# A change to a kernel

A Trainium2 kernel in raw Bass. Each change is traced through the code before it is run; then its result is given, and at the end why.

## The inputs

From the reference program:

~~~python
kernel_name = 'mk_prb_d2_jaxref_r4_2d12f4'
~~~

The reference program's inputs, by name, type and shape:

~~~text
L0_attn_x: float32 [1, 2048, 512]
L0_attn_Wqkv: float32 [512, 1536]
L0_attn_bqkv: float32 [1536]
L0_attn_Wo: float32 [512, 512]
L0_attn_bo: float32 [512]
L0_ffn_Wg: float32 [2, 512]
L0_ffn_W0a: float32 [1024, 512]
L0_ffn_b0a: float32 [1024]
L0_ffn_W0b: float32 [512, 1024]
L0_ffn_b0b: float32 [512]
L0_ffn_W1a: float32 [1024, 512]
L0_ffn_b1a: float32 [1024]
L0_ffn_W1b: float32 [512, 1024]
L0_ffn_b1b: float32 [512]
L1_attn_log_decay: float32 [16]
L1_attn_Wq: float32 [512, 512]
L1_attn_Wk: float32 [512, 512]
L1_attn_Wv: float32 [512, 512]
L1_attn_Wo: float32 [512, 512]
L1_attn_Wg1: float32 [512, 32]
L1_attn_Wg2: float32 [32, 512]
L1_attn_norm_w: float32 [512]
L1_ffn_w1: float32 [1408, 512]
L1_ffn_w2: float32 [1408, 512]
L1_ffn_w3: float32 [512, 1408]
~~~

## The kernel

This version passes the check below. Parts that the changes do not touch are left out, as marked.

~~~python
from contextlib import ExitStack
import numpy as np
import concourse.bass as bass
from concourse import mybir
F32 = mybir.dt.float32
F32R = mybir.dt.float32r
BF16 = mybir.dt.bfloat16
U32, I32 = mybir.dt.uint32, mybir.dt.int32
ALU = mybir.AluOpType
ACT = mybir.ActivationFunctionType
AX = mybir.AxisListType
P = 128
T = 2048
D = 512
KT = D // P
CH = 512
NCH = T // CH
# ... lines 18 to 20 left out
TT = CH // P
QT = T // P
NT = QT + 1
# ... lines 24 to 28 left out
NEG = -1e30
class Stage:
# ... lines 31 to 38 left out
    def sb(self, name, shape, dt=F32):
        return self.stack.enter_context(self.nc.sbuf_tensor(f"{self.name}_{name}", shape, dt))
    def ps(self, name, shape):
        return self.stack.enter_context(self.nc.psum_tensor(f"{self.name}_{name}", shape, F32))
    def sem(self, name):
        self.sems.append(self.nc.alloc_semaphore(f"{self.name}_{name}"))
        return self.sems[-1]
# ... lines 46 to 49 left out
        self.eng, self.sem, self.base, self.n = eng, sem, base, 0
# ... lines 51 to 57 left out
def chunk_loop(eng):
    with eng.Fori(0, NCH // 2) as r:
        for par in range(2):
            yield r, par, r * 2 + par
# ... lines 62 to 70 left out
    def __init__(self, st, width, pieces, depth=4, stage=None):
# ... lines 72 to 102 left out
class Quantizer:
# ... lines 104 to 114 left out
    def run(self, pool):
# ... lines 116 to 124 left out
        def add(acc, x):
            step(pool.tensor_tensor(acc, acc, x, ALU.add))
        def fold(buf, n):
            while n > 1:
                add(buf[:, 0:n // 2], buf[:, n - n // 2:n])
# ... lines 130 to 135 left out
        for j, (w_d, q_d, sums_d) in enumerate(self.weights):
            load(w_d, 0)
            load(w_d, 1)
            for k in range(self.PIECES):
# ... lines 140 to 142 left out
                else:
                    magnitude(self.raw[k % 2][:], self.raw[k % 2][:])
                    add(self.below[:], self.raw[k % 2][:])
# ... lines 146 to 152 left out
            pool.dma_start(self.total[:], sums_d.rearrange("(a p) -> a p", a=1).to_broadcast([P, P])
# ... lines 154 to 156 left out
            for i, half in enumerate((0.5, -0.5)):
                pool.tensor_scalar(self.thr[:, i:i + 1], self.total[:, 0:1], 1.0 / (D * GH), 1e-8, ALU.mult, ALU.add
# ... lines 159 to 188 left out
def newton_step(dve, chain, out, tmp, var, eps):
    chain.link(dve.tensor_tensor(tmp, out, out, ALU.mult))
    chain.link(dve.scalar_tensor_tensor(out=tmp, in0=var, scalar=eps, in1=tmp, op0=ALU.add, op1=ALU.mult))
    chain.link(dve.tensor_scalar(tmp, tmp, -0.5, 1.5, ALU.mult, ALU.add))
    chain.link(dve.tensor_tensor(out, out, tmp, ALU.mult))
class TokenNorm:
    LINKS = 5
    def __init__(self, st, x, xh, xl, ident, turned_out, eps, raw=None):
        self.raw = x if raw is None else raw
        self.x, self.xh, self.xl, self.ident, self.out, self.eps = x, xh, xl, ident, turned_out, eps
# ... lines 199 to 229 left out
    def turn(self, pe, c):
        if c:
            pe.wait_ge(self.xl_ready, c * KT)
        for t in range(TT):
            pe.wait_ge(self.normed, c * TT + t + 1)
            for k in range(KT):
                ins = pe.transpose(self.out[:, k, t * P:(t + 1) * P], self.x[c % 2][:, t, k * P:(k + 1) * P], self.ident)
# ... lines 237 to 245 left out
class Early:
    def __init__(self, st):
        self.wah, self.wbh = st.sb("wah", [P, 2, KT * FH], F32R), st.sb("wbh", [P, 2, KT * FH], F32R)
        self.cst = st.sb("cst", [P, 3, P])
        self.ident, self.neg_q, self.neg_k = (st.sb(n, [P, P], BF16) for n in ("ident", "neg_q", "neg_k"))
# ... lines 251 to 268 left out
def normed_qkv_stage(nc, early, w_d, bqk_d, bv_d, x_d, cst_d, wg_d, diff, xn_d, qh_d, ql_d, kh_d, kl_d, v_d, alibi):
    NQK, NP = 2 * KT, 2 * KT + TT
    STATS_AT, ROOT_AT, NORM_AT, GATES_AT, TURN_AT, HIGH_AT, LOW_AT = 0, 1, 2, 4, 5, 6, 7
    with Stage(nc, "qkv") as st:
# ... lines 273 to 276 left out
        ident, eps = early.cst[:, 0, :], st.sb("eps", [P, 1])
# ... lines 278 to 297 left out
        norm = TokenNorm(st, x, xh, xl, ident, turned, eps)
# ... lines 299 to 301 left out
        def _(sp):
# ... lines 303 to 310 left out
            sp.dma_start(early.cst[:], cst_d).then_inc(ident_in, 16)
# ... lines 312 to 393 left out
        def _(dve):
# ... lines 395 to 402 left out
            def gates(c):
                for t in range(TT):
# ... lines 405 to 408 left out
                    dve.tensor_tensor_reduce(out=product[:], in0=x[c % 2][:, t, :], in1=wg[:, 0, :], scale=1.0, scalar=0.0,
                                             op0=ALU.mult, op1=ALU.add, accum_out=diff[:, n:n + 1]).then_inc(gated, 1)
# ... lines 411 to 416 left out
            for i, t in enumerate((early.ident, early.neg_q, early.neg_k)):
                dve.tensor_copy(t[:], early.cst[:, i, :]).then_inc(bf_ready, 1)
# ... lines 419 to 423 left out
            for c in range(NCH):
                for m in range(NP):
                    dve.wait_ge(made, c * NP + m + 1)
                    if m < NQK:
# ... lines 428 to 430 left out
                        dve.tensor_scalar(full[:, m % 4, :], acc[:, m % 4, :], bqk[:, m:m + 1],
                                          float(HD) ** -0.5 if m < KT else 1.0,
                                          ALU.add, ALU.mult).then_inc(taken, 1)
                        if m:
                            low(n - 1)
                    else:
# ... lines 437 to 441 left out
                        dve.tensor_tensor(vb[:, t, :], acc[:, m % 4, :], bv[:], ALU.add).then_inc(taken, 1)
# ... lines 443 to 463 left out
MAIN = [(c, kt) for c in range(NCH) for kt in range(TT * (c + 1))]
UNITS = [(t, g) for t in range(QT) for g in range(t // TT + 1)]
NS = len(MAIN)
NPAIR = NH // 2
CHUNK_END = [sum(TT * (b + 1) for b in range(c + 1)) for c in range(NCH)]
LEAD, FIRST_LEAD = 28, 20
MAX_LAG, STORE_LAG, FETCH_LAG, FETCH_BEFORE = 2, 2, 8, 3
def main_span(c, kt):
    off = max(kt - TT * c, 0) * P
    return off, min(off, CH - 2 * P)
# ... lines 474 to 476 left out
def units_ahead(g):
    return min(FIRST_LEAD + 3 * (g // 2), g + LEAD, NPAIR * NS)
def step_of_unit(v):
    return -1 if v < FIRST_LEAD else next(g for g in range(0, NPAIR * NS, 2) if units_ahead(g + 2) > v)
def first_step_of(n):
    return n // NCH * NS + (CHUNK_END[n % NCH - 1] if n % NCH else 0)
def last_unit_of(n):
    return n // NCH * NS + CHUNK_END[n % NCH] - 1
class Route:
    def __init__(self, st):
        self.diff = st.sb("diff", [P, QT])
        self.idx, self.take = st.sb("idx", [P, NT], U32), st.sb("take", [P, NT], U32)
        self.f0, self.f1, self.expert = st.sb("f0", [P, NT]), st.sb("f1", [P, NT]), st.sb("expert", [P, NT], I32)
class Router:
    PAD, PARTS = 16, 5
    def __init__(self, st, rt, room, cst_d, ids_d, dump_d, idx_d, out):
        self.rt, self.cst_d, self.ids_d, self.dump_d, self.idx_d, self.out = rt, cst_d, ids_d, dump_d, idx_d, out
        cst, work = room
        self.cst = cst[:, 0:2 * P + NT + QT]
        self.tri, self.ones = cst[:, 0:P], cst[:, P:2 * P]
        self.starts, self.token = cst[:, 2 * P:2 * P + NT], cst[:, 2 * P + NT:2 * P + NT + QT]
        n = self.PARTS * (self.PAD + QT)
        self.counts_all = work[:, 0:n]
        self.counts = work[:, 0:n].rearrange("p (a b) -> p a b", a=self.PARTS)
        self.rank, self.place = work[:, n:n + NT], work[:, n + NT:n + NT + QT]
        self.base = work[:, n + 2 * NT:n + 2 * NT + 1]
        self.ids, self.pos = st.sb("ids", [P, QT], U32), st.sb("pos", [P, QT], U32)
        self.cst_in, self.ids_in = st.sem("route_cst_in"), st.sem("route_ids_in")
        self.cleared, self.counted = st.sem("route_cleared"), st.sem("route_counted")
        self.ranked, self.rank_taken = st.sem("route_ranked"), st.sem("route_rank_taken")
        self.step, self.placed = st.sem("route_step"), st.sem("route_placed")
        self.filled, self.scattered, self.idx_in = st.sem("route_filled"), st.sem("route_scattered"), st.sem("route_idx_in")
    def load(self, eng):
        eng.dma_start(self.cst, self.cst_d).then_inc(self.cst_in, 16)
        eng.dma_start(self.ids[:], self.ids_d).then_inc(self.ids_in, 16)
    def count(self, dve):
        pad = self.PAD
        dve.memset(self.counts_all, 0.0).then_inc(self.cleared, 1)
        dve.wait_ge(self.cleared, 1)
        chain = Chain(dve, self.counted, 0)
        chain.link(dve.tensor_scalar(self.counts[:, 0, pad:], self.rt.diff[:], 0.0, None, ALU.is_ge))
        for i in range(self.PARTS - 1):
            shift = 2 ** i
            chain.link(dve.tensor_tensor(self.counts[:, i + 1, pad:], self.counts[:, i, pad:],
                                         self.counts[:, i, pad - shift:pad + QT - shift], ALU.add))
        assert chain.n == self.PARTS
    def ranks(self, pe):
        pad = self.PAD
        pe.wait_ge(self.cst_in, 16)
        pe.wait_ge(self.counted, self.PARTS)
        pe.matmul(self.out[:, 0:QT], self.tri, self.counts[:, 0, pad:], start=True, stop=False)
        pe.matmul(self.out[:, 0:QT], self.ones, self.counts[:, 4, pad - 1:pad - 1 + QT], start=False, stop=True)
        pe.matmul(self.out[:, QT:NT], self.ones, self.counts[:, 4, pad + QT - 1:pad + QT], start=True, stop=True
                  ).then_inc(self.ranked, 1)
    def places(self, dve):
        rt, first = self.rt, self.counts[:, 0, self.PAD:]
        dve.wait_ge(self.ranked, 1)
        dve.tensor_copy(self.rank, self.out[:, 0:NT]).then_inc(self.rank_taken, 1)
        dve.wait_ge(self.rank_taken, 1)
        rank = self.rank[:, 0:QT]
        chain = Chain(dve, self.step, 0)
        chain.link(dve.tensor_scalar(rt.f0[:], self.starts, self.rank[:, QT:NT], None, ALU.is_lt))
        chain.link(dve.tensor_scalar(rt.f1[:], rt.f0[:], -1.0, 1.0, ALU.mult, ALU.add))
        chain.link(dve.tensor_copy(rt.expert[:], rt.f1[:]))
        chain.link(dve.tensor_reduce(self.base, rt.f0[:], AX.X, ALU.add))
        chain.link(dve.tensor_scalar(self.base, self.base, float(P), None, ALU.mult))
        chain.link(dve.tensor_tensor(self.place, self.token, rank, ALU.subtract))
        chain.link(dve.tensor_scalar(self.place, self.place, self.base, None, ALU.add))
        chain.link(dve.tensor_tensor(rank, rank, self.place, ALU.subtract))
        chain.link(dve.tensor_scalar(rank, rank, -1.0, None, ALU.add))
        chain.link(dve.tensor_tensor(rank, rank, first, ALU.mult))
        chain.link(dve.tensor_tensor(self.place, self.place, rank, ALU.add))
        dve.tensor_copy(self.pos[:], self.place).then_inc(self.placed, 1)
    def store(self, pool):
        by_place = self.idx_d.rearrange("(j p) a -> p (j a)", p=P)
        pool.wait_ge(self.ids_in, 16)
        pool.dma_start(self.idx_d, self.dump_d).then_inc(self.filled, 16)
        pool.wait_ge(self.filled, 16)
        pool.wait_ge(self.placed, 1)
        for t in range(QT):
            pool.indirect_dma_start(self.idx_d, bass.IndirectOffsetOnAxis(ap=self.pos[:, t:t + 1], axis=0),
                                    self.ids[:, t:t + 1], None).then_inc(self.scattered, 16)
        pool.wait_ge(self.scattered, QT * 16)
        pool.dma_start(self.rt.idx[:], by_place, allow_slow_non_contiguous=True).then_inc(self.idx_in, 16)
        pool.wait_ge(self.idx_in, 16)
def attention_stage(nc, early, aq_d, ak_d, qh_d, ql_d, kh_d, kl_d, v_d, rows_d, att_d, sum_d, rt, route_d, w, ahead, ternary):
    with Stage(nc, "att") as st:
        cst, ident, neg_q, neg_k = early.cst, early.ident, early.neg_q, early.neg_k
        qs, ks = ([Early.operands(t) for t in pair] for pair in ((w.wah, w.wal), (w.wbh, w.wbl)))
        vs = [st.sb(f"vs{i}", [P, QT, 4 * HD]) for i in range(2)]
        probs = st.sb("probs", [P, 4, 2, CH])
        maxes = st.sb("maxes", [P, 2, QT, NCH])
        negmax = st.sb("negmax", [P, 2, TT])
        turned = st.sb("turned", [P, P])
        split = turned[:].rearrange("p (t a h) -> p a h t", t=TT, h=2)[:, 0:2]
        rows = [st.sb(f"rows{i}", [P, TT, HD]) for i in range(2)]
        att = st.sb("att", [P, 2, CH])
        scores = st.ps("scores", [P, 2, 2, CH])
        unit = st.ps("unit", [P, 2, CH])
        outp = st.ps("outp", [P, 2, CH])
        turned_set, ones_set = st.sem("turned_set"), st.sem("ones_set")
        pair_in = [st.sem(f"pair_in{i}") for i in range(2)]
        v_in, row_in, rows_stored = ([st.sem(f"{n}{i}") for i in range(2)] for n in ("v_in", "row_in", "rows_stored"))
# ... lines 580 to 585 stand in the diff
        SPLIT_FROM, SPLIT_EVERY = 25, 3
        NG, NN = NPAIR * NS, NPAIR * NCH
# ... lines 588 to 593 stand in the diff
            eng.dma_start(vs[p % 2][:, :, HD:3 * HD], v_d[:, p * 2 * HD:(p + 1) * 2 * HD].rearrange(
                "(t p) d -> p t d", p=P)).then_inc(v_in[p % 2], 16)
        @block.sync
        def _(sp):
            def queries(p, t):
                load_queries(sp, qs[p % 2], p, t, qh_d, ql_d, aq_d, pair_in[p % 2])
            def keys(p, t):
                load_keys(sp, ks[p % 2], p, t, kh_d, kl_d, ak_d, pair_in[p % 2])
            first, late, whole = slice(0, T - CH), slice(T - CH, T), slice(0, T)
            def store(p, c):
                n = p * NCH + c
                sp.wait_ge(copied, n + 1)
                for h in range(2):
                    o, s = (HD, 0) if h == 0 else (2 * HD, 3 * HD)
                    sp.dma_start(att_d[(p * 2 + h) * HD:(p * 2 + h + 1) * HD, c * CH:(c + 1) * CH],
                                 att[o:o + HD, c % 2, :]).then_inc(stored[c % 2], 16)
                    sp.dma_start(sum_d[p * 2 + h:p * 2 + h + 1, c * CH:(c + 1) * CH], att[s:s + 1, c % 2, :]
                                 ).then_inc(stored[c % 2], 16)
            queries(1, first)
            queries(1, late)
            keys(1, whole)
            load_values(sp, 1)
            for p in range(NPAIR):
                if p:
                    store(p - 1, NCH - 1)
                    if p + 1 < NPAIR:
                        sp.wait_ge(summed, p * NS)
                        queries(p + 1, late)
                        keys(p + 1, whole)
                        load_values(sp, p + 1)
                store(p, 0)
                store(p, 1)
                if p + 2 < NPAIR:
                    sp.wait_ge(scored, p * NS + NS - QT)
                    queries(p + 2, first)
                store(p, 2)
            store(NPAIR - 1, NCH - 1)
        @block.tensor
        def _(pe):
            def unit_product(v, h):
                p, (t, g) = v // NS, UNITS[v % NS]
                par = p % 2
                width, cover = unit_span(t, g)
                if p and v % NS == 0 and h == 0:
                    pe.wait_ge(pair_in[par], (p + 1) // 2 * 3 * LOADS * 16)
                if v:
                    pe.wait_ge(unit_taken, 2 * v + h - 1)
                diag = g == t // TT
                last = pe.matmul(unit[:, h, 0:cover], qs[par][0:SROWS, h, t * P:(t + 1) * P],
                                 ks[par][0:SROWS, h, g * CH:g * CH + cover], start=True, stop=not diag)
                if diag:
                    last = pe.matmul(unit[:, h, width - P:width], ident[:], neg_q[:], start=False, stop=True)
                last.then_inc(unit_made, 1)
            def score(g):
                p, (c, kt) = g // NS, MAIN[g % NS]
                par, n = p % 2, p * NCH + c
                off, start = main_span(c, kt)
                if kt == 0:
                    pe.wait_ge(row_in[n % 2], (n // 2 + 1) * 16)
                if g % NS == 0:
                    pe.wait_ge(v_in[par], (p // 2 + 1) * 16)
                if g == 0:
                    pe.wait_ge(ones_set, 2)
# ... lines 657 to 668 stand in the diff
                n = p * NCH + c
                off, _ = main_span(c, kt)
                pe.wait_ge(exped, g + 1)
                if kt == 0 and n == 1:
                    pe.wait_ge(router.rank_taken, 1)
                if kt == 0 and n >= 2:
                    pe.wait_ge(copied, n - 1)
                for h in range(2):
                    last = pe.matmul(outp[v_cols(h), c % 2, off:CH], vs[p % 2][:, kt, v_cols(h)],
                                     probs[:, g % 4, h, off:CH], start=kt == 0, stop=kt == TT * (c + 1) - 1,
                                     skip_group_check=True)
                last.then_inc(summed, 1)
            for v in range(FIRST_LEAD):
                if v == TT:
                    router.ranks(pe)
                for h in range(2):
                    unit_product(v, h)
            for g in range(0, NG, 2):
                units = range(units_ahead(g), units_ahead(g + 2))
                if units:
                    unit_product(units[0], 0)
                score(g)
                if units:
                    unit_product(units[0], 1)
                score(g + 1)
                if units:
                    unit_product(units[1], 0)
                    unit_product(units[1], 1)
                if g:
                    sums(g - 2)
                    sums(g - 1)
                for v in units[2:]:
                    unit_product(v, 0)
                    unit_product(v, 1)
            sums(NG - 2)
            sums(NG - 1)
        @block.scalar
        def _(act):
            def copy_out(p, c):
                n = p * NCH + c
                act.wait_ge(summed, p * NS + CHUNK_END[c])
                if n >= 2:
                    act.wait_ge(stored[c % 2], n // 2 * 64)
                act.activation(att[:, c % 2, :], outp[:, c % 2, :], ACT.Copy).then_inc(copied, 1)
            def store_rows(n):
                act.wait_ge(rows_ready, n + 1)
                for r in range(2 * 2):
                    act.dma_start(rows_d[n, r, :].rearrange("(t b q) -> b t q", t=TT, q=HD), rows[n % 2][r:P:HD, :, :]
                                  ).then_inc(rows_stored[n % 2], 16)
            def fetch_rows(n):
                p, c = divmod(n, NCH)
                act.wait_ge(rows_stored[n % 2], (n // 2 + 1) * 64)
                act.dma_start(qs[p % 2][SROWS:SROWS + 2, :, c * CH:(c + 1) * CH].bitcast(F32),
                              rows_d[n].rearrange("(a h) q -> a h q", h=2)).then_inc(row_in[n % 2], 16)
            def stored_at(n):
                made = step_of_unit(min(last_unit_of(n) + MAX_LAG, NG - 1))
                return made + STORE_LAG if made >= 0 else -1
            def fetched_at(n):
                return min(stored_at(n) + FETCH_LAG, first_step_of(n) - FETCH_BEFORE) if stored_at(n) >= 0 else -1
            def move_rows(g):
                for n in range(NN):
                    if stored_at(n) == g:
                        store_rows(n)
                for n in range(NN):
                    if fetched_at(n) == g:
                        fetch_rows(n)
            router.load(act)
            load_values(act, 0)
            move_rows(-1)
            for g in range(NG):
# ... lines 739 to 744 stand in the diff
                if kt == 2 and g > 2:
                    copy_out((g - 3) // NS, MAIN[(g - 3) % NS][0])
                move_rows(g)
                piece, between = divmod(g - SPLIT_FROM, SPLIT_EVERY)
                if g >= SPLIT_FROM and not between and piece < len(ahead):
                    ws.hi(act, piece)
            copy_out(NPAIR - 1, NCH - 1)
            for i in range(2):
                act.wait_ge(stored[i], NN // 2 * 64)
        @block.vector
        def _(dve):
            def take(v, h):
                t, g = UNITS[v % NS]
                width, _ = unit_span(t, g)
                dve.wait_ge(unit_made, 2 * v + h + 1)
                dve.tensor_reduce(maxes[:, h, t, g:g + 1], unit[:, h, 0:width], AX.X, ALU.max).then_inc(unit_taken, 1)
            def finish_max(n, link):
                c = n % NCH
                if link == 0:
                    dve.wait_ge(unit_taken, 2 * (last_unit_of(n) + 1))
                    if n:
                        dve.wait_ge(rows_ready, n)
                    ins = dve.tensor_reduce(negmax[:], maxes[:, :, c * TT:(c + 1) * TT, 0:c + 1], AX.X, ALU.max, negate=True)
                else:
                    dve.wait_ge(max_step, n * MAX_LINKS + link)
                if link == 1:
                    ins = dve.tensor_copy(split[:, 0].bitcast(F32R), negmax[:])
                if link == 2:
                    ins = dve.tensor_tensor(split[:, 1].bitcast(F32R), negmax[:], split[:, 0], ALU.subtract)
                if link == 3:
                    if n >= 2:
                        dve.wait_ge(rows_stored[n % 2], n // 2 * 64)
# ... lines 777 to 788 stand in the diff
                    if 2 * v + h in link_at:
                        finish_max(*link_at[2 * v + h])
        @block.gpsimd
        def _(pool):
            pool.memset(turned[:], 0.0).then_inc(turned_set, 1)
            for i in range(2):
                pool.memset(vs[i][:].rearrange("p t (a b) -> p t a b", b=HD)[:, :, 0:4:3, :], 1.0).then_inc(ones_set, 1)
            pool.wait_ge(exped, 1)
            router.store(pool)
            for j in range(len(ahead)):
                ws.load(pool, j)
                if j:
                    ws.lo(pool, j - 1)
            ws.lo(pool, len(ahead) - 1)
            quantizer.run(pool)
def attention_constants():
    i, j = np.arange(P)[:, None], np.arange(P)[None, :]
    cst = np.stack([np.eye(P), np.where(j > i, NEG, 0.0), np.where(i > j, NEG, 0.0)], axis=1).astype(np.float32)
    slope = np.float32([1.0 / 2 ** (h / 2) for h in range(NH)])
    hi = (slope.view(np.uint32) & np.uint32(0xFFFFF000)).view(np.float32)
    lo = slope - hi
    pos = np.arange(T, dtype=np.float32)
    one = np.ones(T, np.float32)
    q = np.stack([np.stack([-pos, hi[h] * one, -pos, lo[h] * one]) for h in range(NH)])
    k = np.stack([np.stack([hi[h] * one, pos, lo[h] * one, pos, one, one]) for h in range(NH)])
    return cst, q.reshape(NH * 4, T), k.reshape(NH * 6, T)
class ExpertWeights:
    def __init__(self, st, early, up_d, down_d, wo_d):
        self.wah, self.wbh = early.wah, early.wbh
        self.wal, self.wbl = (st.sb(n, [P, 2, KT * FH], F32R) for n in ("wal", "wbl"))
        self.woh, self.wol = st.sb("woh", [P, KT, D], F32R), st.sb("wol", [P, KT, D], F32R)
        def pieces(e):
            up = [(up_d[e][k * P:(k + 1) * P, :], slice(k * FH, (k + 1) * FH)) for k in range(KT)]
            down = [(down_d[e][f * P:(f + 1) * P, :], slice(f * D, (f + 1) * D)) for f in range(FT)]
            return ([(d, self.wah[:, e, s], self.wal[:, e, s]) for d, s in up]
                    + [(d, self.wbh[:, e, s], self.wbl[:, e, s]) for d, s in down])
        self.first, self.second = pieces(0), pieces(1)
        self.first += [(wo_d[k * P:(k + 1) * P, :], self.woh[:, k, :], self.wol[:, k, :]) for k in range(KT)]
def gather(pool, out, rows_d, rt, j):
    return pool.indirect_dma_start(out, None, rows_d, bass.IndirectOffsetOnAxis(ap=rt.take[:, j:j + 1], axis=0))
def projection_stage(nc, w, rt, xg, spread_d, xn_d, x_d, att_d, sum_d, out_d):
    HC = CH // 2
    NHC, PER = T // HC, HC // P
    QUAD = P // NCH
    with Stage(nc, "proj") as st:
        at = [st.sb(f"at{i}", [P, KT, HC]) for i in range(2)]
        ath, atl = ([st.sb(f"{n}{i}", [P, KT, HC], F32R) for i in range(2)] for n in ("ath", "atl"))
        inv, spread = st.sb("inv", [P, CH]), st.sb("spread", [P, KT, P])
        y = st.sb("y", [P, 4, D])
        acc = st.ps("acc", [P, 4, D])
        wide = [st.ps(f"wide{i}", [P, KT, HC]) for i in range(2)]
        ws = WeightSplit(st, FH, w.second, 3)
        at_in, x_in = ([st.sem(f"{n}{i}") for i in range(2)] for n in ("at_in", "x_in"))
        cleared, sum_in, spread_in = st.sem("cleared"), st.sem("sum_in"), st.sem("spread_in")
        inverted, widened, scaled = st.sem("inverted"), st.sem("widened"), st.sem("scaled")
        hi_ready, lo_ready = st.sem("hi_ready"), st.sem("lo_ready")
        made, added, stored = st.sem("made"), st.sem("added"), [st.sem(f"stored{i}") for i in range(2)]
        clamped, gathered = st.sem("clamped"), st.sem("gathered")
        block = st.block()
        pieces_at = [range(n * len(w.second) // NHC, (n + 1) * len(w.second) // NHC) for n in range(NHC)]
        def half_rows(ap, n):
            return ap[n * HC:(n + 1) * HC, :].rearrange("(t p) d -> p t d", p=P)
        def y_half(n):
            return y[:, n % 2 * PER:(n % 2 + 1) * PER, :]
        @block.sync
        def _(sp):
            def load_att(n):
                if n >= 2:
                    sp.wait_ge(lo_ready, n - 1)
                sp.dma_start(at[n % 2][:], feat(att_d)[:, :, n * HC:(n + 1) * HC]).then_inc(at_in[n % 2], 16)
            def load_rows(n):
                if n >= 2:
                    sp.wait_ge(stored[n % 2], n // 2 * 16)
                sp.dma_start(y_half(n), half_rows(x_d, n)).then_inc(x_in[n % 2], 16)
            sp.wait_ge(cleared, 1)
            for c in range(NCH):
                sp.dma_start(inv[c * QUAD:c * QUAD + NH, :], sum_d[:, c * CH:(c + 1) * CH]).then_inc(sum_in, 16)
            load_att(0)
            load_att(1)
            load_rows(0)
            load_rows(1)
# ... lines 870 to 920 left out
        def _(dve):
# ... lines 922 to 934 left out
            for n in range(NHC):
# ... lines 936 to 939 left out
                for t in range(PER):
                    i = n * PER + t
                    dve.wait_ge(made, i + 1)
                    dve.tensor_tensor(y[:, i % 4, :], y[:, i % 4, :], acc[:, i % 4, :], ALU.add).then_inc(added, 1)
# ... lines 944 to 953 left out
def experts_stage(nc, w, rt, xg, ident, ba_d, bb_d, bo_d, xn_d, x1a_d, x1_d):
    HT = FT // 2
    with Stage(nc, "moe") as st:
# ... lines 957 to 978 left out
        def _(pe):
# ... lines 980 to 986 left out
            def x_turn(j):
# ... lines 988 to 991 left out
                for k in range(KT):
                    last = pe.transpose(xt[:, k, :], xg[j % 2][:, k * P:(k + 1) * P], ident)
# ... lines 994 to 1003 left out
            def h_turn(j):
                for half in range(2):
# ... lines 1006 to 1008 left out
                    for i in range(HT):
                        last = pe.transpose(ht[:, half, i, :], g[:, half, i * P:(i + 1) * P], ident)
# ... lines 1011 to 1069 left out
        def _(dve):
# ... lines 1071 to 1073 left out
            def select(j):
                if j:
                    dve.wait_ge(z_ready, 2 * j)
                dve.scalar_tensor_tensor(out=bsel[:].rearrange("p a n -> p (a n)"), in0=ba[:, 0, :], scalar=rt.f0[:, j:j + 1],
                                         in1=ba[:, 1, :], op0=ALU.mult, op1=ALU.add).then_inc(selected, 1)
            def z_half(j, half):
# ... lines 1080 to 1084 left out
                dve.tensor_tensor(z[:, half, :], up[:, half, :], bsel[:, half, :], ALU.add).then_inc(z_ready, 1)
            def mix(j, half):
                dve.wait_ge(gelued, 2 * j + half + 1)
                dve.wait_ge(relued, 2 * j + half + 1)
                dve.scalar_tensor_tensor(out=g[:, half, :], in0=g[:, half, :], scalar=rt.f0[:, j:j + 1],
                                         in1=r[:, half, :], op0=ALU.mult, op1=ALU.add).then_inc(mixed, 1)
# ... lines 1091 to 1093 left out
            def down_bias(j):
                if j:
                    dve.wait_ge(based, j)
                dve.scalar_tensor_tensor(out=bdn[:], in0=bb[:, 0, :], scalar=rt.f0[:, j:j + 1],
                                         in1=bb[:, 1, :], op0=ALU.mult, op1=ALU.add).then_inc(bdn_ready, 1)
            def finish(j):
                dve.wait_ge(downed, j + 1)
                dve.wait_ge(based, j + 1)
                dve.tensor_tensor(y[j % 3][:], y[j % 3][:], down[:, j % 2, :], ALU.add).then_inc(added, 1)
# ... lines 1103 to 1130 left out
        def _(pool):
# ... lines 1132 to 1143 left out
            def base(j):
                pool.wait_ge(bdn_ready, j + 1)
                pool.wait_ge(fetched[j % 3], (j // 3 + 1) * 16)
                pool.tensor_tensor(y[j % 3][:], y[j % 3][:], bdn[:], ALU.add).then_inc(based, 1)
# ... lines 1148 to 1155 left out
            pool.tensor_tensor(bb[:, 1, :], bb[:, 1, :], bo[:], ALU.add).then_inc(b_ready, 1)
# ... lines 1157 to 1174 left out
def glu_stage(nc, w1_d, w2_d, w3_d, xh_d, xl_d, resid_d, out_d):
    LOAD = 3
    with Stage(nc, "glu") as st:
# ... lines 1178 to 1203 left out
        def _(sp):
            load_weights(sp, 0)
            for r, par, c in chunk_loop(sp):
                sp.wait_ge(downed, c * GT + GT)
                sp.dma_start(xh[par][:].bitcast(F32), tok(feat(xh_d), c)).then_inc(x_in[par], 16)
                sp.dma_start(xl[par][:].bitcast(F32), tok(feat(xl_d), c)).then_inc(x_in[par], 16)
# ... lines 1210 to 1212 left out
        def _(pe):
            pe.sem_inc(downed, LEAD)
            for r, par, c in chunk_loop(pe):
                def up_product(f):
                    n = par * GT + f
# ... lines 1218 to 1220 left out
                    for w, u in ((w1, u1), (w2, u2)):
                        for k in range(KT):
                            pe.matmul(u[:, n % 2, :], w[:, k, s], xh[par][:, k, :], start=k == 0, stop=False)
                            last = pe.matmul(u[:, n % 2, :], w[:, k, s], xl[par][:, k, :], start=False, stop=k == KT - 1)
                    last.then_inc(upped, 1)
                def down_product(f):
                    n = par * GT + f
# ... lines 1228 to 1234 left out
                pe.wait_ge(x_in[par], r * 32 + 32)
# ... lines 1236 to 1243 left out
        def _(act):
# ... lines 1245 to 1247 left out
            for r, par, c in chunk_loop(act):
                def high(f):
                    n = par * GT + f
# ... lines 1251 to 1253 left out
                for f in range(GT):
                    n = par * GT + f
# ... lines 1256 to 1260 left out
        def _(dve):
# ... lines 1262 to 1265 left out
            for r, par, c in chunk_loop(dve):
                def low(f):
                    n = par * GT + f
# ... lines 1269 to 1271 left out
                for f in range(GT):
                    n = par * GT + f
# ... lines 1274 to 1280 left out
                dve.tensor_tensor(y[:], resid[:], down[:], ALU.add).then_inc(added, 1)
# ... lines 1282 to 1284 left out
        def _(pool):
            pool.sem_inc(y_free, 1)
            for r, par, c in chunk_loop(pool):
# ... lines 1288 to 1293 left out
class Ring:
# ... lines 1295 to 1306 left out
    def taken(self, kind, c, n=0):
        e = self.READER[kind]
        return e, sum(self.READER[p[0]] == e for p in self.order[:self.at[kind, c, n] + 1])
# ... lines 1310 to 1312 left out
def lightning_stage(nc, cst_d, w_d, wg1_d, wg2_d, decay_p_d, decay_f_d, norm_w_d, x_d, zh_d, zl_d, out_d):
    with Stage(nc, "lin") as st:
        NC = 4 * P + HD + KT * P + P + 1
        cst = st.sb("cst", [P, NC])
        at = np.cumsum([0, P, P, P, P, HD, KT * P, P, 1])
        dist, causal, cpos, diag, msel, spread, ident, kpos = (cst[:, a:b] for a, b in zip(at[:-1], at[1:]))
# ... lines 1319 to 1331 left out
        kt_, kd = st.sb("kt", [P, KT, CH]), st.sb("kd", [P, KT, TT, P])
# ... lines 1333 to 1348 left out
        norm = TokenNorm(st, [x, x], [xh, xh], [xl, xl], ident, None, eps)
# ... lines 1350 to 1354 left out
        scored, score_taken = st.sem("scored"), st.sem("score_taken")
# ... lines 1356 to 1378 left out
        def _(sp):
            for t in range(TT):
                sp.dma_start(x[:, t, :], rows_of(x_d, 0)[:, t, :]).then_inc(first_in[t], 16)
            for dst, src in ((cst, cst_d), (ld_p, decay_p_d), (ld_f, decay_f_d), (nw, norm_w_d)):
# ... lines 1383 to 1407 left out
        def _(pe):
# ... lines 1409 to 1422 left out
            def norm_turn(c):
                for t in range(TT):
                    out = slot("norm", c, t)
                    pe.wait_ge(norm.normed, c * TT + t + 1)
                    for k in range(KT):
                        last = pe.transpose(out[:, k * P:(k + 1) * P], x[:, t, k * P:(k + 1) * P], ident)
# ... lines 1429 to 1462 left out
            def scores(c, t):
# ... lines 1464 to 1475 left out
                last.then_inc(scored, 1)
# ... lines 1477 to 1512 left out
            for c in range(NCH):
# ... lines 1514 to 1541 left out
                for g in range(KT):
                    out = slot("turn", c, g)
                    wait_taken(pe, "k", c, g)
                    for t in range(TT):
                        last = pe.transpose(out[:, t * P:(t + 1) * P], kt_[:, g, t * P:(t + 1) * P], ident)
                    last.then_inc(made, 1)
                for t in range(TT):
                    scores(c, t)
# ... lines 1550 to 1557 left out
        def _(act):
# ... lines 1559 to 1596 left out
            for c in range(NCH):
                if c:
                    square(c - 1)
                    act.wait_ge(scored, c * TT)
# ... lines 1601 to 1637 left out
        def _(dve):
# ... lines 1639 to 1664 left out
            def add_output(c):
                dve.wait_ge(r_in, c * 16 + 16)
                for t in range(TT):
                    dve.tensor_tensor(y[:, t, :], y[:, t, :], arrived(dve, "out", c, t), ALU.add
                                      ).then_inc(taken["dve"], 1)
            def decay(c, t, g):
                n = (c * TT + t) * KT + g
                dve.wait_ge(scored, c * TT + t + 1)
# ... lines 1673 to 1676 left out
            def advance(c, t):
# ... lines 1678 to 1681 left out
                dve.tensor_tensor(fresh[:], upd[:].rearrange("p (g f) -> p g f", f=P),
                                  diag.rearrange("p (a f) -> p a f", a=1).to_broadcast([P, KT, P]),
# ... lines 1684 to 1688 left out
                dve.tensor_tensor(state[(n + 1) % 2][:], decayed[:], fresh[:], ALU.add).then_inc(state_ready, 1)
# ... lines 1690 to 1695 left out
            for g in range(KT):
                s = slice(g * HPG, (g + 1) * HPG)
                dve.tensor_tensor(pair_decay[:, s, :], pair_decay[:, s, :],
                                  causal.rearrange("p (a c) -> p a c", a=1).to_broadcast([P, HPG, P]),
                                  ALU.mult).then_inc(masked, 1)
            dve.tensor_copy(k_decay[:].rearrange("p (h d) -> p h d", d=HD),
                            k_decay16[:].rearrange("p (h a) -> p h a", a=1).to_broadcast([P, NH, HD])).then_inc(masked, 1)
            dve.wait_ge(masked, KT + 1)
            for c in range(NCH):
# ... lines 1705 to 1709 left out
                for g in range(KT):
                    wait_taken(dve, "q", c, g)
                    dve.tensor_tensor(qd[:, g, :].rearrange("p (t c) -> p t c", c=P),
                                      qt[:, g, :].rearrange("p (t c) -> p t c", c=P),
                                      q_decay[:, g:g + 1, :].to_broadcast([P, TT, P]), ALU.mult).then_inc(qd_ready, 1)
# ... lines 1715 to 1723 left out
                for g in range(KT):
                    if c and g == 0:
                        dve.wait_ge(updated, c * TT)
                    dve.tensor_tensor(kd[:, g, :, :], arrived(dve, "turn", c, g).rearrange("p (t f) -> p t f", f=P),
                                      k_decay[:, g * P:(g + 1) * P].rearrange("p (a f) -> p a f", a=1).to_broadcast([P, TT, P]),
# ... lines 1729 to 1737 left out
        def _(pool):
# ... lines 1739 to 1741 left out
            for c in range(NCH):
                for t in range(TT):
# ... lines 1744 to 1746 left out
                    pool.tensor_tensor(decayed[:], state[n % 2][:],
                                       c_decay[:].rearrange("p (g a) -> p g a", a=1).to_broadcast([P, KT, P]),
# ... lines 1749 to 1761 left out
def build(nc, i, out):
# ... lines 1763 to 1772 left out
    with Stage(nc, "route") as st:
# ... lines 1774 to 1776 left out
        with Stage(nc, "moew") as wst:
# ... lines 1778 to 1780 left out
            with Stage(nc, "rows") as xst:
                xg = [xst.sb(f"xg{n}", [P, D]) for n in range(2)]
                projection_stage(nc, w, rt, xg, i["spread_heads"], xn_d, i["x"], att_d, sum_d, x1a_d)
                experts_stage(nc, w, rt, xg, early.cst[:, 0, :], i["ba"], i["bb"], i["bo"], xn_d, x1a_d, x1_d)
# ... lines 1785 to 1787 left out
def routing_constants():
    p, c = np.arange(P)[:, None], np.arange(P)[None, :]
    token = np.arange(QT)[None, :] * P + p
    cst = np.concatenate([p <= c, np.ones((P, P)), np.broadcast_to(np.arange(NT) * P, (P, NT)), token], axis=1)
    dump = T + np.arange(NT * P)[:, None]
    return cst.astype(np.float32), token.astype(np.uint32), dump.astype(np.uint32)
# ... lines 1794 to 1829 left out
~~~

## The check

Each version is built for the chip and then run in the instruction-level simulator with its race detector on. The run must end, and the outputs must be finite and agree with the reference within bounds. A version can fail by a data race, a semaphore race, a deadlock, NaN or inf, wrong values, a read of memory that it has not written, or a refusal by the build. The simulator fills memory that was never written with NaN and refuses most reads of bytes that still belong to an earlier tile.

## Change 1, to the kernel above

~~~diff
--- before.py
+++ after.py
@@ -580,6 +580,7 @@
         unit_made, unit_taken = st.sem("unit_made"), st.sem("unit_taken")
         max_step, rows_ready = st.sem("max_step"), st.sem("rows_ready")
         scored, exped, summed = st.sem("scored"), st.sem("exped"), st.sem("summed")
+        hid_later = st.sem("hid_later")
         copied, stored = st.sem("copied"), [st.sem(f"stored{i}") for i in range(2)]
         block = st.block()
         MAX_LINKS = 3
@@ -588,6 +589,8 @@
         ws = WeightSplit(st, FH, ahead, 2)
         quantizer = Quantizer(st, ternary)
         router = Router(st, rt, quantizer.raw, *route_d, outp[:, 1, :])
+        def diagonals(g):
+            return g // NS * QT + sum(kt >= TT * c for c, kt in MAIN[:g % NS])
         def v_cols(h):
             return slice(h * 2 * HD, (h + 1) * 2 * HD)
         def load_values(eng, p):
@@ -657,12 +660,8 @@
                 if g >= 2:
                     pe.wait_ge(exped, g - 1)
                 for h in range(2):
-                    diag = kt >= TT * c
                     last = pe.matmul(scores[:, g % 2, h, start:CH], ks[par][:, h, kt * P:(kt + 1) * P],
-                                     qs[par][:, h, c * CH + start:(c + 1) * CH], start=True, stop=not diag)
-                    if diag:
-                        last = pe.matmul(scores[:, g % 2, h, off:off + P], ident[:], neg_k[:],
-                                         start=False, stop=True)
+                                     qs[par][:, h, c * CH + start:(c + 1) * CH], start=True, stop=True)
                 last.then_inc(scored, 1)
             def sums(g):
                 p, (c, kt) = g // NS, MAIN[g % NS]
@@ -739,6 +738,8 @@
                 p, (c, kt) = g // NS, MAIN[g % NS]
                 off, _ = main_span(c, kt)
                 act.wait_ge(scored, g + 1)
+                if kt >= TT * c:
+                    act.wait_ge(hid_later, diagonals(g) + 1)
                 if g >= 4:
                     act.wait_ge(summed, g - 3)
                 act.activation(probs[:, g % 4, :, off:CH], scores[:, g % 2, :, off:CH], ACT.Exp).then_inc(exped, 1)
@@ -777,12 +778,23 @@
                     dve.transpose(rows[n % 2][:].rearrange("p t q -> p (t q)"), turned[:]).then_inc(rows_ready, 1)
                 else:
                     ins.then_inc(max_step, 1)
+            def hide_later(g):
+                c, kt = MAIN[g % NS]
+                if kt >= TT * c:
+                    block_ = scores[:, g % 2, :, (kt - TT * c) * P:(kt - TT * c + 1) * P]
+                    dve.wait_ge(scored, g + 1)
+                    dve.tensor_tensor(block_, block_, cst[:, 2:3, :].to_broadcast([P, 2, P]), ALU.add).then_inc(hid_later, 1)
             router.count(dve)
             dve.wait_ge(turned_set, 1)
             link_at = {2 * last_unit_of(n) + 2 + link: (n, link) for n in range(NN) for link in range(MAX_LINKS + 1)}
+            hidden_at = {}
+            for g in range(NG):
+                hidden_at.setdefault(min(units_ahead(g // 2 * 2) + g % 2, NG + 1), []).append(g)
             for v in range(NG + 2):
                 if v == FIRST_LEAD:
                     router.places(dve)
+                for g in hidden_at.get(v, ()):
+                    hide_later(g)
                 for h in range(2):
                     if v < NG:
                         take(v, h)
~~~

### Trace

1. Hunks in order.
 - Semaphore `hid_later` is added.
 - Helper `diagonals(g)` counts the diagonal steps before g.
 - In `score`, the `ident`/`neg_k` matmul into `scores[:, g % 2, h, off:off + P]` goes, and the main matmul now has `stop=True`.
 - On the scalar engine, the Exp of a diagonal step gains a wait on `hid_later`.
 - On the vector engine, `hide_later(g)` adds `cst[:, 2:3, :]` in place to a [P, 2, P] block of `scores`. A table `hidden_at` places it in the `v` loop.

2. Sizes. TT = 4 and NCH = 4, so MAIN holds 4 + 8 + 12 + 16 = 40 steps and NS = 40. `dve.transpose` with `rows[n % 2][r:P:HD]` for four r gives HD = 32. D = 512 then gives NH = 16, NPAIR = 8 and NG = 320; the NH line is left out, but the argument below needs only NPAIR of at least 2. Diagonal steps, as index within a pair: 0..3, 8..11, 20..23, 36..39.

3. Is the mask the same? `cst` plane 2 is `np.where(i > j, NEG, 0.0)`, with key i on partitions and query j along the free dimension. The old product was identity times `neg_k`, a copy of that plane. The block starts at (kt - TT*c)*P, which is `off`. For kt - 4c = 3, off = 384 and start = 256, so the block lies inside what the matmul wrote. The values match, and -1e30 under Exp gives 0.

4. Is the new operand legal? `block_` is fp32 in PSUM and `cst` is in SBUF. The Trainium skill allows VectorE one tensor input from PSUM and 4-byte writes there, which this meets. `early.cst` is read in the earlier stage by `dve.tensor_copy(t[:], early.cst[:, i, :])`, so it has landed by then. Its two halves lie in two banks, each along the free dimension of the same partitions.

5. Can engines meet in a bank in ordinary steps? PE writes slot g % 2 after `pe.wait_ge(exped, g - 1)`, that is, after Exp of g-2. The vector add waits `scored >= g + 1`. Exp waits `hid_later >= diagonals(g) + 1`. So the order is PE, then vector, then scalar, provided the k-th increment of `hid_later` really belongs to the k-th diagonal step. That proviso needs the order in `hidden_at`.

6. `hidden_at` in the first trips. units_ahead(0) = 20, units_ahead(2) = 23, units_ahead(4) = 26. g = 0 lands at v = 20, 1 at 21, 2 at 23, 3 at 24.
 - For g = 0, PE issues unit_product(20, 0), which needs `unit_taken >= 39`; the vector engine has made 40 takes before v = 20. score(0) follows, so `hide_later(0)` gets its wait.
 - For g = 1, PE issues unit_product(20, 1) before score(1), and it needs 40 takes. The vector engine takes (20, 0) and (20, 1), then hides 1 at v = 21. This closes.
 - At v = 20 `router.places` comes first. It needs `ranked`, which PE issues at v == TT = 4.

7. A middle trip, g = 100 (index 20 of pair 2): units_ahead(100) = min(170, 128, 320) = 128. So 100 is at v = 128, 101 at 129, 102 at 130, 103 at 131: strictly rising. PE's sums(98) and sums(99) need exped 100, whose masks came earlier. Does the scalar engine's `store_rows` close a loop with this? For n, `stored_at` is made + 2, and the masks in front of the last max link belong to steps up to made + 1. Exp of made + 2 has already been issued when `move_rows` runs, so no loop forms.

8. The last trips. units_ahead(g) = min(20 + 3*(g//2), g + 28, 320) reaches 320 at g = 292 and stays there. For every even g from 292 to 318 the key is min(320, 321) = 320; for every odd g from 293 to 319 it is 321. Is the order still that of g? The lists are hidden_at[320] = [292, 294, ..., 318] and hidden_at[321] = [293, 295, ..., 319]. All even steps come before all odd ones.

9. Which of these act? `hide_later` returns without doing anything off the diagonal. Pair 7 starts at 280, and its diagonals from 292 on are 300..303 and 316..319. The vector engine therefore runs, in order, 300, 302, 316, 318, and only then 301, 303, 317, 319.

10. Running it. Let B = diagonals(300).
 - `hide_later(300)`: scored reaches 301; the add raises `hid_later` to B + 1. Exp(300) passes.
 - `hide_later(302)` waits `scored >= 303`. score(301) needs exped 300. score(302) needs `exped >= 301`, met by Exp(300). sums(298) and sums(299), issued in the iteration of 300, need exped 300. So scored reaches 303, and the add raises `hid_later` to B + 2.
 - Exp(301) waits `hid_later >= B + 2`: met by the mask of 302, so Exp(301) reads an unmasked block. That would be wrong numbers if the run could end.
 - Exp(302) waits `hid_later >= B + 3`. The next vector instruction is the add of `hide_later(316)`, behind `dve.wait_ge(scored, 317)`.
 - PE: score(303) needs exped 302, which Exp(301) gives. sums(300) and sums(301) pass. score(304) needs `exped >= 303`, i.e. Exp(302).

11. Does anything else raise these counts? `hid_later` is incremented only in `hide_later`, `exped` only after the Exp line, `scored` only in `score`. The vector engine waits for scored 317 with scored at 304, PE waits for exped 303 with 302, and the scalar engine waits for B + 3 with B + 2. The Trainium skill has VectorE and ScalarE as strict FIFO, so the later masks of 301 and 303 cannot overtake. A cycle of three engines is closed.

12. Could a race be reported first? Exp(301) and the mask of 301 would conflict, but that mask is never reached. The mask of 302 follows scored 303, which follows Exp(300) on the same slot. All `hid_later` increments come from the vector engine in order, so no two engines compete for its count.

13. Weighing. Mask, operand, bank order and the steps up to 299 hold. The collapsed tail of `hidden_at` stops the run on every schedule near step 302 of 320. The unmasked Exp(301) would give wrong values, but the outputs are never compared. The forecast is a deadlock.

Verdict before the run: it deadlocks (chance of passing: 3 in 100).

### Result

The version deadlocked.

~~~text
DeadlockException: Deadlock detected!
simulate(): machine quiescent with 13 timeline(s) still parked — deadlock:
  Core 0: ACT waits for DVE, DVE waits for PE, PE waits for ACT.
  The program has branches, so an instruction said to be still to come may never run.
  Core 0: ACT is stuck at I-6723 (DMACopy, kernel.py:715): att_rows_ready (Sem113) is 31 and must be >= 32. DVE I-8722 (StreamTranspose, kernel.py:778) would add 1, but comes 13 instructions after I-8698, where DVE is stuck.
  Core 0: DVE is stuck at I-8698 (TensorTensor, kernel.py:786): att_scored (Sem114) is 295 and must be >= 301. PE I-5228 (Matmult, kernel.py:663) would add 1, but comes 1 instruction after I-5227, where PE is stuck; 24 more instructions would add to it.
  Core 0: PE is stuck at I-5227 (Matmult, kernel.py:663): att_exped (Sem115) is 293 and must be >= 294. ACT I-67
~~~

## Trying a fix

ACT, after Exp(292), waits in `store_rows(31)` for att_rows_ready 32, having 31: `step_of_unit(319)` is 290 and `STORE_LAG` is 2. DVE must supply it in `finish_max(31, 3)`, since `link_at` puts that block's links at 640 to 643, trips v = 320 and 321. But the new `min(..., NG + 1)` puts even steps from 292 on at v = 320, ahead of these links, so DVE stands in `hide_later(300)` with att_scored 295 of 301. PE cannot issue score(295) with att_exped 293 of 294; the message is cut after that. Step 7's argument stops short of this tail; step 8's disorder would strike later. A repair must put steps 292 to 319 behind the last link, in order; moving ACT's store could delay rows instead.

~~~diff
--- before.py
+++ after.py
@@ -790,6 +790,7 @@
             hidden_at = {}
             for g in range(NG):
-                hidden_at.setdefault(min(units_ahead(g // 2 * 2) + g % 2, NG + 1), []).append(g)
-            for v in range(NG + 2):
+                at = units_ahead(g // 2 * 2) + g % 2
+                hidden_at.setdefault(at if at < NG else NG + 2, []).append(g)
+            for v in range(NG + 3):
                 if v == FIRST_LEAD:
                     router.places(dve)
~~~

Steps to 291 keep keys up to 319. Steps 292 to 319 share key 322 in rising order, after link 643, so rows_ready reaches 32 without them and each Exp counts its own mask. At v = 322 there is no take and no link. All units are issued by PE's iteration 290, so late masks hold up no take. The remaining risk is a race or a wrong value at the new in-place add that the deadlock hid, which looks small. Chance of passing: 90 in 100.

The patched version passed the check.

The run confirms that the one list behind the links lets the version finish and agree with the reference; it was not run on a chip. The patch cures the cycle and the order of the masks together; no run tested the halves apart. The mask stays on the vector engine. "A repair must put steps 292 to 319 behind the last link" is too wide: `hide_later` acts only on 300 to 303 and 316 to 319. "the new `min(..., NG + 1)` puts even steps from 292 on at v = 320" names the wrong bound: the sum inside that `min` never exceeds 321, so it changes no key, and the collapse comes from the bound `NPAIR * NS` in `units_ahead`.

## Why change 1 failed

The deciding rule, from the code, is that waits close a cycle in each engine's issue order. Before change 1 the wait in `store_rows(31)` closed no cycle: the vector engine never waited on `scored`, and PE issues the last units it takes in iteration 290, behind no Exp later than 289. The skill's strict FIFO for ScalarE and VectorE, and its account of unsatisfiable waits, mean a chip would hang too (not run).

The trace in hindsight. The forecast was right, but by a wrong cycle: step 8 found the collapsed tail, and step 10 followed the wrong wait. Step 7 is false: "the masks in front of the last max link belong to steps up to made + 1". For n = 31, made + 1 is 291, yet the masks of 300, 302, 316 and 318 come before its first link, and those of 301, 303, 317 and 319 before its link 3. Step 10, "scored reaches 301" and "Exp(300) passes": the run stops before either, so the rest of step 10 is never reached. Step 11 has the three engines right but not the waits: the scalar engine waits for `rows_ready`, not for `hid_later`, and its counts for `scored` and `exped` are never reached. Step 13, "the steps up to 299 hold" and "near step 302": the scalar engine stops after Exp(292). The even-before-odd order of step 9 is a second, real fault, never reached; the patched version's single list in rising order lacks it. The count 32 settles NPAIR = 8. Step 3's "The values match" holds only up to rounding, since `neg_k` is a BF16 copy of the plane; Exp gives 0 either way.

To carry over. When a wait is inserted into an engine's issue order, list what that engine issues behind it and which other engines need that before the wait can be met. Where a clamped key places the wait, check the last trip's pending work, not just a middle trip.
